# A change to a kernel

A Trainium2 kernel in Tile for eight cores. Each change is traced through the code before it is run; then its result is given, and at the end why.

## The reference

~~~python
import numpy as np
import jax
import jax.numpy as jnp
def _softmax(x, axis=-1):
    return jax.nn.softmax(x, axis=axis)
def _gelu(x):
    return jax.nn.gelu(x, approximate=True)
def _silu(x):
    return jax.nn.silu(x)
def _sigmoid(x):
    return jax.nn.sigmoid(x)
def _layernorm(x, axis=-1, eps=1e-05):
    m = jnp.mean(x, axis=axis, keepdims=True)
    v = jnp.var(x, axis=axis, keepdims=True)
    return (x - m) / jnp.sqrt(v + eps)
def _scatter_add(tgt, idx, src, axis=0):
    return tgt.at[idx].add(src)
def _segment_sum(src, seg, n):
    return jax.ops.segment_sum(src, seg, n)
kernel_name = 'mk_recurrent_d1_jaxref_r8_e9e358'
def setup_float32(seed: int=0):
    np.random.seed(seed)
    _w = jnp.asarray
    def _L0_attn_setup():
        import jax, jax.numpy as jnp
        import numpy as np
        D_MODEL = 128
        NUM_HEADS = 16
        HEAD_DIM = D_MODEL // NUM_HEADS
        WINDOW = 128
        SCALE = HEAD_DIM ** (-0.5)
        key = jax.random.key(0)
        ks = jax.random.split(key, 5)
        B, S = (2, 256)
        x = jax.random.normal(ks[0], (B, S, D_MODEL), dtype=jnp.float32)
        init = lambda k: jax.random.normal(k, (D_MODEL, D_MODEL), dtype=jnp.float32) * D_MODEL ** (-0.5)
        return {'x': x, 'Wq': init(ks[1]), 'Wk': init(ks[2]), 'Wv': init(ks[3]), 'Wo': init(ks[4])}
    _L0_attn_in = _L0_attn_setup()
    def _L0_ffn_setup():
        import jax, jax.numpy as jnp
        import numpy as np
        E, D, F = (8, 128, 512)
        B, S = (4, 256)
        def _layernorm(x, g, b, eps=1e-05):
            mu = jnp.mean(x, axis=-1, keepdims=True)
            var = jnp.var(x, axis=-1, keepdims=True)
            return (x - mu) * jax.lax.rsqrt(var + eps) * g + b
        key = jax.random.key(0)
        ks = jax.random.split(key, 5)
        return {'input_features': jax.random.normal(ks[0], (B, S, D), jnp.float32), 'centroids': jax.random.normal(ks[1], (E, D), jnp.float32) * 0.1, 'ln_g': jnp.ones((E, D), jnp.float32), 'ln_b': jnp.zeros((E, D), jnp.float32), 'w1': jax.random.normal(ks[2], (E, F, D), jnp.float32) * (1.0 / np.sqrt(D).astype(np.float32)), 'b1': jnp.zeros((E, F), jnp.float32), 'w2': jax.random.normal(ks[3], (E, D, F), jnp.float32) * (1.0 / np.sqrt(F).astype(np.float32)), 'b2': jnp.zeros((E, D), jnp.float32)}
    _L0_ffn_in = _L0_ffn_setup()
    _d = {'L0_attn_x': _L0_attn_in['x'], 'L0_attn_Wq': _L0_attn_in['Wq'], 'L0_attn_Wk': _L0_attn_in['Wk'], 'L0_attn_Wv': _L0_attn_in['Wv'], 'L0_attn_Wo': _L0_attn_in['Wo'], 'L0_ffn_centroids': _L0_ffn_in['centroids'], 'L0_ffn_ln_g': _L0_ffn_in['ln_g'], 'L0_ffn_ln_b': _L0_ffn_in['ln_b'], 'L0_ffn_w1': _L0_ffn_in['w1'], 'L0_ffn_b1': _L0_ffn_in['b1'], 'L0_ffn_w2': _L0_ffn_in['w2'], 'L0_ffn_b2': _L0_ffn_in['b2']}
    _x0 = _d['L0_attn_x']
    _d['L0_attn_x'] = jax.random.normal(jax.random.fold_in(jax.random.key(0), 1), (4, 512, 128), dtype=_x0.dtype)
    del _x0
    return _d
def reference_float32(L0_attn_x, L0_attn_Wq, L0_attn_Wk, L0_attn_Wv, L0_attn_Wo, L0_ffn_centroids, L0_ffn_ln_g, L0_ffn_ln_b, L0_ffn_w1, L0_ffn_b1, L0_ffn_w2, L0_ffn_b2):
    def _L0_attn_ref(x, Wq, Wk, Wv, Wo):
        import jax, jax.numpy as jnp
        import numpy as np
        D_MODEL = 128
        NUM_HEADS = 16
        HEAD_DIM = D_MODEL // NUM_HEADS
        WINDOW = 128
        SCALE = HEAD_DIM ** (-0.5)
        B, S, _ = x.shape
        def heads(W):
            return (x @ W.T).reshape(B, S, NUM_HEADS, HEAD_DIM).transpose(0, 2, 1, 3)
        q, k, v = (heads(Wq), heads(Wk), heads(Wv))
        attn = jnp.einsum('bhqd,bhkd->bhqk', q, k) * SCALE
        idx = jnp.arange(S)
        band = jnp.abs(idx[:, None] - idx[None, :]) <= WINDOW
        attn = jnp.where(band[None, None], attn, -jnp.inf)
        attn = jax.nn.softmax(attn, axis=-1)
        out = jnp.einsum('bhqk,bhkd->bhqd', attn, v)
        out = out.transpose(0, 2, 1, 3).reshape(B, S, D_MODEL)
        return out @ Wo.T
    def _L0_ffn_ref(input_features, centroids, ln_g, ln_b, w1, b1, w2, b2):
        import jax, jax.numpy as jnp
        import numpy as np
        E, D, F = (8, 128, 512)
        B, S = (4, 256)
        def _layernorm(x, g, b, eps=1e-05):
            mu = jnp.mean(x, axis=-1, keepdims=True)
            var = jnp.var(x, axis=-1, keepdims=True)
            return (x - mu) * jax.lax.rsqrt(var + eps) * g + b
        Bf, Sf, Df = input_features.shape
        x = input_features.reshape(-1, Df)
        aff = x @ centroids.T
        assign = jnp.argmax(aff, axis=1)
        order = jnp.argsort(assign)
        xs = x[order]
        es = assign[order]
        alpha = jax.nn.sigmoid(jnp.take_along_axis(aff[order], es[:, None], axis=1))
        nE = centroids.shape[0]
        y = jnp.zeros_like(xs)
        for e in range(nE):
            h = _layernorm(xs, ln_g[e], ln_b[e])
            h = jax.nn.relu(h @ w1[e].T + b1[e])
            ye = xs + h @ w2[e].T + b2[e]
            y = y + jnp.where((es == e)[:, None], ye, 0.0)
        out_sorted = alpha * y + (1.0 - alpha) * xs
        inv = jnp.argsort(order)
        return out_sorted[inv].reshape(Bf, Sf, Df)
    x = L0_attn_x
    xn = _layernorm(x, axis=-1)
    s = _L0_attn_ref(xn, L0_attn_Wq, L0_attn_Wk, L0_attn_Wv, L0_attn_Wo)
    g = _silu(_L0_ffn_ref(xn, L0_ffn_centroids, L0_ffn_ln_g, L0_ffn_ln_b, L0_ffn_w1, L0_ffn_b1, L0_ffn_w2, L0_ffn_b2))
    x = x + s * g
    return x
_drawn_inputs = setup_float32
def setup_float32(seed=0):
    import zlib
    import numpy as np
    out = dict(_drawn_inputs(seed))
    spreads = {'L0_ffn_ln_g': (1.0, 0.6),
     'L0_ffn_ln_b': (0.0, 0.8),
     'L0_ffn_b1': (0.0, 0.8),
     'L0_ffn_b2': (0.0, 0.8)}
    factors = {}
    for name, (base, spread) in spreads.items():
        noise = np.random.default_rng([zlib.crc32(name.encode()), seed]).standard_normal(out[name].shape)
        drawn = base * np.exp(spread * noise) if base else spread * noise
        out[name] = jnp.asarray(drawn.astype(out[name].dtype))
    for name, factor in factors.items():
        out[name] = (out[name] * factor).astype(out[name].dtype)
    return out
def setup_inputs():
    return {k: jnp.asarray(v).astype(jnp.bfloat16) for k, v in setup_float32(0).items()}
def reference(**inputs):
    out = reference_float32(**{k: v.astype(jnp.float32) for k, v in inputs.items()})
    return jax.tree.map(lambda v: v.astype(jnp.bfloat16), out)
~~~

## The kernel

This version passes the check below. Lines that stand in the diff are not repeated here, as marked.

~~~python
import numpy as np
import ml_dtypes
import concourse.bass as bass
from concourse import mybir
from concourse.libnrt import PhysicalAddress, logical_to_physical_core_id
from concourse.replica_groups import get_dma_mask_from_physical
from concourse.kernels.custom_comms.mesh import tile_mesh_allgather_device
BF = mybir.dt.bfloat16
F32 = mybir.dt.float32
U32 = mybir.dt.uint32
I32 = mybir.dt.int32
ALU = mybir.AluOpType
ACTF = mybir.ActivationFunctionType
AX = mybir.AxisListType
EPS = 1e-5
SCALE = 8.0 ** -0.5
BIG = 1e30
CAP = 64
SAFE = 64.0
GROUPS = [list(range(8))]
def input_shard_spec():
    all8 = ("core_a", "core_b", "hbm")
    return {
        "L0_attn_x": (("core_a", "core_b"), None, None),
        "L0_ffn_ln_g": (all8, None),
        "L0_ffn_ln_b": (all8, None),
        "L0_ffn_w1": (all8, None, None),
        "L0_ffn_b1": (all8, None),
        "L0_ffn_w2": (all8, None, None),
    }
def kernel(tc, ins, outs):
    nc = tc.nc
    x = ins["L0_attn_x"]
    out = outs[0]
    eye = np.eye(128, dtype=np.float32)
    k_np = np.zeros((128, 476), np.float32)
    k_np[:, 0:128] = eye
    k_np[:, 128:256] = eye[::-1]
    for p in range(128):
        k_np[p, 256 + (p // 8) % 4] = 1.0
    k_np[:, 260:268] = np.arange(8)
    k_np[:, 268:332] = np.arange(1, 65)
    k_np[:, 332:460] = np.triu(np.ones((128, 128)))
    for p in range(128):
        k_np[p, 460 + p // 8] = 1.0
    c_k = nc.inline_tensor(k_np.astype(ml_dtypes.bfloat16), name="c_const")
# ... lines 47 to 62 stand in the diff
        nc.scalar.dma_start(out=cid[:], in_=c_k[:, :])
        ident = cid[:, 0:128]
        iota64 = cid[:, 268:332]
        tri = cid[:, 332:460]
        heads = cid[:, 460:476]
        w1n = sb.tile([128, 4, 128], BF, name="w1n")
        nc.sync.dma_start(out=w1n[:].rearrange("p c d -> p (c d)"), in_=ins["L0_ffn_w1"][0].rearrange("(p c) d -> p (c d)", c=4))
        wnat = sb.tile([128, 4, 128], BF, name="wnat")
        nc.scalar.dma_start(out=wnat[:, 0, :], in_=ins["L0_attn_Wq"][:, :])
        w2n = sb.tile([128, 512], BF, name="w2n")
        nc.sync.dma_start(out=w2n[:], in_=ins["L0_ffn_w2"][0])
        nc.scalar.dma_start(out=wnat[:, 1, :], in_=ins["L0_attn_Wk"][:, :])
        nc.scalar.dma_start(out=wnat[:, 2, :], in_=ins["L0_attn_Wv"][:, :])
        nc.sync.dma_start(out=wnat[:, 3, :], in_=ins["L0_attn_Wo"][:, :])
        gb = sb.tile([128, 2], BF, name="gb")
        nc.gpsimd.dma_start(out=gb[:, 0:1], in_=ins["L0_ffn_ln_g"][0].rearrange("(p o) -> p o", o=1))
        nc.gpsimd.dma_start(out=gb[:, 1:2], in_=ins["L0_ffn_ln_b"][0].rearrange("(p o) -> p o", o=1))
        b1r = sb.tile([1, 512], BF, name="b1r")
        nc.gpsimd.dma_start(out=b1r[:], in_=ins["L0_ffn_b1"][:, :])
        cent = sb.tile([8, 128], BF, name="cent")
        nc.gpsimd.dma_start(out=cent[:], in_=ins["L0_ffn_centroids"][:, :])
        b2n = sb.tile([8, 128], BF, name="b2n")
        nc.gpsimd.dma_start(out=b2n[:], in_=ins["L0_ffn_b2"][:, :])
        E = mybir.EngineType
        order = tc.manual_schedule(engines={E.PE, E.Activation, E.DVE, E.Pool})
# ... lines 88 to 98 stand in the diff
        nc.sync.dma_start(out=xe[0:64, :], in_=x[0][bass.ds(sh * 384, 128), :].rearrange("(p t) d -> p (t d)", t=2))
        nc.sync.dma_start(out=xe[64:128, :], in_=x[0][bass.ds(sh * 128 + 128, 128), :].rearrange("(p t) d -> p (t d)", t=2))
        ones = sb.tile([128, 128], BF, name="ones")
        nc.vector.memset(ones[:], 1.0)
        on128 = sb.tile([1, 128], BF, name="on128")
# ... lines 104 to 109 stand in the diff
        xs = [xa, xb_, xc]
        st = sb.tile([128, 3, 6], F32, name="st")
        mv = sb.tile([128, 3, 2], F32, name="mv")
        for b in range(3):
            nc.vector.bn_stats(st[:, b, :], xs[b])
        for b in range(3):
            nc.vector.bn_aggr(mv[:, b, :], st[:, b, :])
        vv = sb.tile([128, 5], F32, name="vv")
        nc.vector.tensor_scalar_add(vv[:, 0:3], mv[:, :, 1], EPS)
        nc.vector.tensor_scalar(out=vv[:, 3:5], in0=mv[:, 0:2, 1], scalar1=1.0 + EPS, scalar2=EPS + EPS * EPS, op0=ALU.mult, op1=ALU.add)
        rr = sb.tile([128, 5], F32, name="rr")
        nc.scalar.activation(rr[:], vv[:], ACTF.Ln)
        nc.scalar.activation(rr[:], rr[:], ACTF.Exp, scale=-0.5)
        cf = sb.tile([128, 12], F32, name="cf")
# ... lines 124 to 194 stand in the diff
        nc.vector.tensor_copy(centT[:], aps[:, 768:776])
# ... lines 196 to 203 stand in the diff
        def keep_ge(ap, sign, n):
            nc.gpsimd.affine_select(out=ap, in_=ap, pattern=[[0, n], [-sign, 128]], base=0, channel_multiplier=sign,
# ... lines 206 to 225 stand in the diff
                    h = 4 * (2 * gp + gi) + m
                    pv(P, gi, 0, 0, 0, h)
                    pv(P, gi, 384, 1, 1, h)
# ... lines 229 to 277 stand in the diff
        def vcopy(vps):
            nc.vector.tensor_copy(vaug[:, :, :, 0:8], vps[:, 0:384].rearrange("p (b h c) -> p b h c", b=3, h=16))
        mx = sb.tile([128, 2, 8], F32, name="mx")
        mi = sb.tile([128, 2, 8], U32, name="mi")
        al = sb.tile([128, 2], F32, name="al")
        mif = sb.tile([128, 2], F32, name="mif")
        oneh = sb.tile([128, 2, 8], BF, name="oneh")
        wgt = sb.tile([128, 2, 8], BF, name="wgt")
        wgT = sb.tile([8, 256], BF, name="wgT")
        ra = sb.tile([128, 2], F32, name="ra")
        u1 = sb.tile([128, 2, 128], BF, name="u1")
        posm = sb.tile([128, 2, 8], BF, name="posm")
        sel = sb.tile([128, 2, 8, 64], BF, name="sel")
# ... lines 291 to 443 stand in the diff
            mm = sb.tile([128, 2, 16], F32, name="mm")
            nm = sb.tile([128, 2, 16], BF, name="nm")
# ... lines 446 to 452 stand in the diff
                nc.tensor.matmul(S[:, 1, 0:384], lhsT=qm[r, m, 128:256], rhs=kT[r, 0:384], start=True, stop=False, **mk)
                nc.tensor.matmul(S[:, 1, 0:128], lhsT=ident, rhs=nu[:], start=False, stop=False, **mk)
# ... lines 455 to 473 stand in the diff
            uT = sb.tile([128, 256], BF, name="uT")
            ng = sb.tile([128, 256], BF, name="ng")
            nc.vector.tensor_copy(uT[:], tp2[:, 0:256])
# ... lines 477 to 483 stand in the diff
                hL = wkp.tile([128, 4, 256], BF, name="P")
                nc.vector.tensor_scalar_max(hL[:], H[:], 0.0)
                for c in range(4):
                    for t in range(2):
                        nc.tensor.matmul(yps[:, t * 128:(t + 1) * 128], lhsT=hL[:, c, t:256:2], rhs=wall2[:, e, c * 128:(c + 1) * 128],
                                         start=False, stop=False, skip_group_check=True)
            gate()
            combine()
        with cond.Else():
            combine()
        order.__exit__(None, None, None)
        with tc.collective(replica_groups=GROUPS, shared_outs=[every[:]], sems=1, stream="out") as cc_:
            recv = cc_.sems[0]
            for arm in tc.SwitchCoreId([mybir.EngineType.Pool], n=512):
                rank = arm.logical % 8
                dst = PhysicalAddress.from_phys(
                    logical_to_physical_core_id(arm.logical - rank, arm.node_id_4), node_id=arm.node_id_4)
                if rank != 0:
                    mask = get_dma_mask_from_physical(arm.pa.phys, dst.phys)
                    for b in range(2):
                        d = 64 * (b ^ (rank & 1))
                        cc_.remote_dma(every[d:d + 64, rank - 1, :], res[64 * b:64 * b + 64, :], remote_sem=recv, dma_engine_mask=mask,
                                       pid=dst.pnc, routing_id=dst.rid)
                else:
                    cc_.wait_entry_barrier(synchronizes=[every[:]])
                    n_inc = 0
                    for r in range(1, 8):
                        src = logical_to_physical_core_id(arm.logical + r, arm.node_id_4)
                        n_inc += 2 * bin(get_dma_mask_from_physical(src, arm.pa.phys)).count("1")
                    cc_.wait_inc(recv, n_inc, acquire=[every[:]])
        orow = out[:, :, :].rearrange("a s d -> (a s) d").rearrange("(k p t) d -> p k (t d)", p=128, t=2)
        nc.scalar.dma_start(out=orow[:, 0, :], in_=res[:])
        nc.sync.dma_start(out=orow[:, 1:8, :], in_=every[:])
~~~

## The check

Each version is built for the chip and then run in the instruction-level simulator with its race detector on. The run must end, and the outputs must be finite and agree with the reference within bounds. A version can fail by a data race, a semaphore race, a deadlock, NaN or inf, wrong values, a read of memory that it has not written, or a refusal by the build. The simulator fills memory that was never written with NaN and refuses most reads of bytes that still belong to an earlier tile. Tile gives a tile its slot at its first write; tiles of one tag take their slots in the order in which the code first writes them, while other ready work may be reordered; a deadlock over slots is found when the kernel is built. The race detector takes semaphore waits and drains, with what follows from them, as order. Queue order serves between TensorE's matmuls and transposes, except in the row-tile case below; on another engine it does not order a compute instruction's write after an earlier compute instruction's read, whatever the distance. It also counts as data races, when nothing orders them, two engines on one PSUM bank and 32-partition quadrant, reads included; two matmuls from different row tiles of one tiling mode into one bank and quadrant; and two Pool instructions in which different Q7 cores both read or both write the same 16 partitions, the cores being counted from each operand's start partition. A wait on an engine's compute instruction covers its earlier compute instructions. Most reads of SBUF or PSUM bytes last written under another tensor's name are refused, padding included.

## Change 1, to the kernel above

~~~diff
--- before.py
+++ after.py
@@ -47,16 +47,14 @@
     nc.scalar.preload_act_table_set("natural_log_exp_and_others")
     with (
         tc.tile_pool(name="sb", bufs=1) as sb,
-        tc.tile_pool(name="wp", bufs=4) as wkp,
-        tc.tile_pool(name="wh", bufs=4) as wkh,
-        tc.psum_pool(name="pss", bufs=2) as pss,
-        tc.psum_pool(name="psh", bufs=2) as psh,
-        tc.psum_pool(name="acc", bufs=1) as acc,
+        tc.tile_pool(name="wp", bufs=10) as wkp,
+        tc.tile_pool(name="wh", bufs=2) as wkh,
+        tc.psum_pool(name="ps", bufs=1) as ps,
     ):
-        def stile(shape, dt, name):
-            return pss.tile(shape, dt, name=name, tag="s")
-        def htile(shape, dt, name):
-            return psh.tile(shape, dt, name=name, tag="h")
+        def pair(tag, shape, dt, name):
+            return ps.tile(shape, dt, name=name, tag=tag)
+        def bank(tag, shape, dt, name):
+            return ps.tile(shape, dt, name=name, tag=tag)
         x4 = sb.tile([128, 4, 128], BF, name="x4")
         nc.sync.dma_start(out=x4[:], in_=x[0].rearrange("(k p) d -> p k d", p=128))
         cid = sb.tile([128, 476], BF, name="cid")
@@ -88,11 +86,9 @@
         order.__enter__()
         zeros = sb.tile([128, 512], BF, name="zeros")
         nc.vector.memset(zeros[:], 0.0)
-        ops = acc.tile([128, 512], F32, name="ops")
-        yacc = acc.tile([128, 4, 128], F32, name="yacc")
-        yflat = yacc[:].rearrange("p q d -> p (q d)")
+        warm = bank("y", [128, 512], F32, "warm")
         for i in range(7):
-            nc.tensor.matmul(yflat, lhsT=zeros[:, 0:128], rhs=zeros[:], start=True, stop=True, skip_group_check=True)
+            nc.tensor.matmul(warm[:], lhsT=zeros[:, 0:128], rhs=zeros[:], start=True, stop=True, skip_group_check=True)
         vh = nc.vector.partition_id() % 2
         sh = nc.sync.partition_id() % 2
         xe = sb.tile([128, 256], BF, name="xe")
@@ -104,6 +100,8 @@
         nc.vector.memset(on128[:], 1.0 / 128.0)
         vaug = sb.tile([128, 3, 16, 9], BF, name="vaug")
         nc.vector.memset(vaug[:], 1.0)
+        every = sb.tile([128, 7, 256], BF, name="every")
+        nc.vector.memset(every[:], 0.0)
         xa = x4[:, bass.ds(vh * 3, 1), :].rearrange("p o d -> p (o d)")
         xb_ = x4[:, bass.ds(vh + 1, 1), :].rearrange("p o d -> p (o d)")
         xc = x4[:, bass.ds(2 - vh, 1), :].rearrange("p o d -> p (o d)")
@@ -124,71 +122,73 @@
         nc.vector.tensor_copy(cf[:], cid[:, 256:268])
         ij = sb.tile([128, 128], BF, name="ij")
         nc.vector.tensor_copy(ij[:], cid[:, bass.ds(vh * 128, 128)])
-        wps = htile([128, 1024], BF, "wps")
+        wps = pair("a", [128, 2048], BF, "wps")
         for c in range(4):
             nc.tensor.transpose(wps[:, c * 128:(c + 1) * 128], w1n[:, c, :], ident)
         w1t = sb.tile([128, 512], BF, name="w1t")
         nc.vector.tensor_copy(w1t[:], wps[:, 0:512])
+        aps = pair("b", [128, 2048], BF, "aps")
+        for i in range(2):
+            nc.tensor.transpose(aps[:, i * 128:(i + 1) * 128], wnat[:, i, :], ident)
         w2v = w2n[:].rearrange("d (p c) -> d c p", c=4)
         for c in range(4):
-            nc.tensor.transpose(wps[:, 512 + c * 128:512 + (c + 1) * 128], w2v[:, c, :], ident)
-        aps = htile([128, 1024], BF, "aps")
-        for i in range(2):
-            nc.tensor.transpose(aps[:, i * 128:(i + 1) * 128], wnat[:, i, :], ident)
+            nc.tensor.transpose(aps[:, 1024 + c * 128:1152 + c * 128], w2v[:, c, :], ident)
         wt = sb.tile([128, 3, 128], BF, name="wt")
         nc.scalar.preload_act_table_set("exp_and_others")
         z = sb.tile([128, 3, 128], BF, name="z")
-        zps = stile([128, 2048], BF, "zps")
+        zps = pair("c", [128, 2048], BF, "zps")
         for b in range(3):
             nc.vector.tensor_scalar(out=z[:, b, :], in0=xs[b], scalar1=mv[:, b, 0:1], scalar2=rr[:, b:b + 1], op0=ALU.subtract, op1=ALU.mult)
             nc.tensor.transpose(zps[:, b * 128:(b + 1) * 128], z[:, b, :], ij[:])
         nc.vector.tensor_copy(wt[:, 0:2, :].rearrange("p a b -> p (a b)"), aps[:, 0:256])
+        zr = sb.tile([128, 384], BF, name="zr")
+        nc.vector.tensor_copy(zr[:], zps[:, 0:384])
         rat = sb.tile([128, 2], F32, name="rat")
         nc.vector.reciprocal(rat[:], rr[:, 0:2])
         nc.vector.tensor_tensor(out=rat[:], in0=rat[:], in1=rr[:, 3:5], op=ALU.mult)
-        zr = sb.tile([128, 384], BF, name="zr")
-        nc.vector.tensor_copy(zr[:], zps[:, 0:384])
         gbf = sb.tile([128, 2], F32, name="gbf")
         nc.gpsimd.tensor_copy(gbf[:], gb[:])
         gn = sb.tile([128, 1], F32, name="gn")
         nc.gpsimd.tensor_scalar(out=gn[:], in0=gbf[:, 1:2], scalar1=gbf[:, 0:1], scalar2=1.0 / 128.0, op0=ALU.subtract, op1=ALU.mult)
         fold = sb.tile([128, 128], BF, name="fold")
         nc.gpsimd.tensor_scalar(out=fold[:], in0=ident, scalar1=gbf[:, 0:1], scalar2=gn[:], op0=ALU.mult, op1=ALU.add)
-        every = sb.tile([128, 7, 256], BF, name="every")
-        nc.gpsimd.memset(every[:], 0.0)
+        cz = sb.tile([128, 128], BF, name="cz")
+        nc.gpsimd.memset(cz[:], 0.0)
+        mneg = sb.tile([128, 256], BF, name="mneg")
+        nc.gpsimd.affine_select(out=mneg[:, 128:256], in_=cz[:], pattern=[[1, 128]], base=0, channel_multiplier=-1, compare_op=ALU.is_ge, fill=-BIG)
+        nc.gpsimd.affine_select(out=mneg[:, 0:128], in_=cz[:], pattern=[[-1, 128]], base=0, channel_multiplier=1, compare_op=ALU.is_ge, fill=-BIG)
         wsend1 = sb.tile([128, 512], BF, name="wsend1")
         wsend2 = sb.tile([128, 512], BF, name="wsend2")
-        nc.vector.tensor_copy(wsend2[:], wps[:, 512:1024])
-        qk = stile([128, 1024], F32, "qk")
-        nc.tensor.matmul(ops[:, 0:256], lhsT=wt[:, 0, :], rhs=zr[:, 0:256], start=True, stop=True)
-        nc.tensor.matmul(qk[:, 0:384], lhsT=wt[:, 1, :], rhs=zr[:], start=True, stop=True)
+        wf = pair("a", [128, 1024], F32, "wf")
+        nc.tensor.matmul(wf[:, 0:512], lhsT=fold[:], rhs=w1t[:], start=True, stop=False)
+        nc.tensor.matmul(wf[:, 0:512].rearrange("d (c p) -> d c p", c=4), lhsT=on128[:], rhs=b1r[:].rearrange("o (p c) -> o c p", c=4), start=False, stop=True)
+        nc.scalar.copy(wsend1[:], wf[:, 0:512])
+        nc.scalar.copy(wsend2[:], aps[:, 1024:1536])
+        wall1 = sb.tile([128, 8, 512], BF, name="wall1")
+        wall2 = sb.tile([128, 8, 512], BF, name="wall2")
+        coll = tc.collective(replica_groups=GROUPS, shared_outs=[wall1[:], wall2[:]], sems=2)
+        cw = coll.__enter__()
+        i1 = cw.remote_dma_broadcast_einops(wall1[:], wsend1[:], remote_sem=cw.sems[0], repeat="R p f -> S p R f")
+        i2 = cw.remote_dma_broadcast_einops(wall2[:], wsend2[:], remote_sem=cw.sems[1], repeat="R p f -> S p R f")
+        cw.wait_inc(cw.sems[0], i1, acquire=[wall1[:]])
+        cw.wait_inc(cw.sems[1], i2, acquire=[wall2[:]])
+        coll.__exit__(None, None, None)
+        qps = bank("o", [128, 512], F32, "qps")
+        kps = bank("y", [128, 512], F32, "kps")
+        nc.tensor.matmul(kps[:, 0:384], lhsT=wt[:, 1, :], rhs=zr[:], start=True, stop=True)
+        nc.tensor.matmul(qps[:, 0:256], lhsT=wt[:, 0, :], rhs=zr[:, 0:256], start=True, stop=True)
         kT = sb.tile([128, 384], BF, name="kT")
+        qb = sb.tile([128, 256], BF, name="qb")
         qm = sb.tile([128, 4, 256], BF, name="qm")
-        nc.scalar.copy(kT[:], qk[:, 0:384])
-        nc.vector.tensor_scalar(out=qm[:, 0, :], in0=ops[:, 0:256], scalar1=cf[:, 0:1], scalar2=None, op0=ALU.mult)
+        nc.scalar.copy(kT[:, 0:256], kps[:, 0:256])
+        nc.vector.tensor_scalar(out=qm[:, 0, :], in0=qps[:, 0:256], scalar1=cf[:, 0:1], scalar2=None, op0=ALU.mult)
+        nc.scalar.copy(kT[:, 256:384], kps[:, 256:384])
+        nc.scalar.copy(qb[:], qps[:, 0:256])
         for b in range(2):
             nc.tensor.transpose(aps[:, 512 + b * 128:640 + b * 128], z[:, b, :], ident)
         nc.tensor.transpose(aps[:, 768:776], cent[:], ident[0:8, 0:8])
         for i in range(2, 4):
             nc.tensor.transpose(aps[:, i * 128:(i + 1) * 128], wnat[:, i, :], ident)
-        wall1 = sb.tile([128, 8, 512], BF, name="wall1")
-        wall2 = sb.tile([128, 8, 512], BF, name="wall2")
-        sqq = sb.tile([128, 256], BF, name="sqq")
-        def fold_mm():
-            wf = htile([128, 512], F32, "wf")
-            nc.tensor.matmul(wf[:], lhsT=fold[:], rhs=w1t[:], start=True, stop=False)
-            nc.tensor.matmul(wf[:].rearrange("d (c p) -> d c p", c=4), lhsT=on128[:], rhs=b1r[:].rearrange("o (p c) -> o c p", c=4), start=False, stop=True)
-            return wf
-        coll = tc.collective(replica_groups=GROUPS, shared_outs=[wall1[:], wall2[:]], sems=2)
-        cw = coll.__enter__()
-        i2 = cw.remote_dma_broadcast_einops(wall2[:], wsend2[:], remote_sem=cw.sems[0], repeat="R p f -> S p R f")
-        def fold_copy(wf):
-            nc.scalar.copy(wsend1[:], wf[:])
-        def fold_send():
-            i1 = cw.remote_dma_broadcast_einops(wall1[:], wsend1[:], remote_sem=cw.sems[1], repeat="R p f -> S p R f")
-            cw.wait_inc(cw.sems[0], i2, acquire=[wall2[:]])
-            cw.wait_inc(cw.sems[1], i1, acquire=[wall1[:]])
-            coll.__exit__(None, None, None)
         zn = sb.tile([128, 256], BF, name="zn")
         nc.vector.tensor_copy(zn[:], aps[:, 512:768])
         centT = sb.tile([128, 8], BF, name="centT")
@@ -196,8 +196,8 @@
         nc.vector.tensor_copy(wt[:, 2, :], aps[:, 256:384])
         wot = sb.tile([128, 128], BF, name="wot")
         nc.vector.tensor_copy(wot[:], aps[:, 384:512])
-        nc.vector.tensor_tensor(out=qm[:, 1:4, :], in0=ops[:, 0:256].unsqueeze(1).to_broadcast([128, 3, 256]),
-                                in1=cf[:, 1:4].unsqueeze(2).to_broadcast([128, 3, 256]), op=ALU.mult)
+        def qmask(m):
+            nc.vector.tensor_scalar(out=qm[:, m, :], in0=qb[:], scalar1=cf[:, m:m + 1], scalar2=None, op0=ALU.mult)
         def pv(P, gi, c0, kb, qb, h):
             nc.tensor.matmul(ops[:, qb * 144 + h * 9:qb * 144 + h * 9 + 9], lhsT=P[:, gi, c0:c0 + 128], rhs=vaug[:, kb, h, :],
                              start=False, stop=False, skip_group_check=True)
@@ -206,20 +206,21 @@
                                     compare_op=ALU.is_ge, fill=0.0)
         def less_max(S, gi, c0, qb, h, nm):
             nc.tensor.matmul(S[:, gi, c0:c0 + 128], lhsT=nm[:, qb, h:h + 1].to_broadcast([128, 128]), rhs=ident, start=False, stop=True, skip_group_check=True)
-        def unit_ab(m, gp, last=False, nm=None):
-            S = stile([128, 2, 512], F32, "S")
+        def unit_ab(tag, m, gp, pe_mask=False, nm=None):
+            S = pair(tag, [128, 2, 512], F32, "S")
             for kb in range(2):
                 for gi in range(2):
                     r = slice(32 * (2 * gp + gi), 32 * (2 * gp + gi) + 32)
                     nc.tensor.matmul(S[:, gi, kb * 256:kb * 256 + 256], lhsT=kT[r, kb * 128:kb * 128 + 128], rhs=qm[r, m, :], start=True, stop=(nm is None), skip_group_check=True)
                     for qb in range(2 if nm is not None else 0):
                         less_max(S, gi, kb * 256 + qb * 128, qb, 4 * (2 * gp + gi) + m, nm)
+            if pe_mask:
+                for gi in range(2):
+                    nc.tensor.matmul(S[:, gi, 128:384], lhsT=ident, rhs=mneg[:], start=False, stop=True, skip_group_check=True)
             P = wkp.tile([128, 2, 512], BF, name="P")
             nc.scalar.activation(P[:], S[:], ACTF.Exp, scale=SCALE)
-            keep_ge(P[:, :, 128:256], 1, 2)
-            if last:
-                nc.vector.tensor_tensor(out=P[:, :, 256:384], in0=P[:, :, 256:384], in1=tri.unsqueeze(1).to_broadcast([128, 2, 128]), op=ALU.mult)
-            else:
+            if not pe_mask:
+                keep_ge(P[:, :, 128:256], 1, 2)
                 keep_ge(P[:, :, 256:384], -1, 2)
             def fin():
                 for gi in range(2):
@@ -229,49 +230,49 @@
                     pv(P, gi, 128, 0, 1, h)
                     pv(P, gi, 256, 1, 0, h)
             return fin
-        def unit_c(gp, nm=None):
-            S = stile([128, 2, 512], F32, "S")
+        def unit_c(tag, gp, pe_mask=False, nm=None):
+            S = pair(tag, [128, 2, 512], F32, "S")
             for m in range(4):
                 for gi in range(2):
                     r = slice(32 * (2 * gp + gi), 32 * (2 * gp + gi) + 32)
                     nc.tensor.matmul(S[:, gi, m * 128:m * 128 + 128], lhsT=kT[r, 256:384], rhs=qm[r, m, 128:256], start=True, stop=(nm is None), skip_group_check=True)
                     if nm is not None:
                         less_max(S, gi, m * 128, 1, 4 * (2 * gp + gi) + m, nm)
+            if pe_mask:
+                for gi in range(2):
+                    nc.tensor.matmul(S[:, gi, :].rearrange("p (m q) -> p m q", m=4), lhsT=ident, rhs=mneg[:, 128:256].unsqueeze(1).to_broadcast([128, 4, 128]), start=False, stop=True, skip_group_check=True)
             P = wkp.tile([128, 2, 512], BF, name="P")
             nc.scalar.activation(P[:], S[:], ACTF.Exp, scale=SCALE)
-            keep_ge(P[:].rearrange("p g (m q) -> p (g m) q", m=4), -1, 8)
+            if not pe_mask:
+                keep_ge(P[:].rearrange("p g (m q) -> p (g m) q", m=4), -1, 8)
             def fin():
                 for gi in range(2):
                     for m in range(4):
                         pv(P, gi, m * 128, 2, 1, 4 * (2 * gp + gi) + m)
             return fin
-        bad = sb.tile([128, 4], F32, name="bad")
+        bad = sb.tile([128, 2], F32, name="bad")
         badb = sb.tile([128, 2], BF, name="badb")
         flag = sb.tile([1, 1], I32, name="flag")
         sqk = sb.tile([128, 384], BF, name="sqk")
-        def bound_k():
-            nc.vector.tensor_tensor(out=sqk[:], in0=kT[:], in1=kT[:], op=ALU.mult)
-        def bound():
-            nks = htile([128, 512], F32, "nks")
-            nc.tensor.matmul(nks[0:16, 0:384], lhsT=heads, rhs=sqk[:], start=True, stop=True)
-            nqs = htile([128, 512], F32, "nqs")
-            nc.tensor.matmul(nqs[0:16, 0:256], lhsT=heads, rhs=sqq[:], start=True, stop=True)
-            nc.vector.tensor_reduce(out=bad[:, 2:3], in_=posm[:].rearrange("p b e -> p (b e)"), op=ALU.max, axis=AX.X)
-            nc.vector.tensor_scalar(out=badb[:, 1:2], in0=bad[:, 2:3], scalar1=CAP + 0.5, scalar2=None, op0=ALU.is_gt)
-            nc.vector.tensor_reduce(out=bad[0:16, 1:2], in_=nks[0:16, 0:384], op=ALU.max, axis=AX.X)
-            nc.vector.tensor_reduce(out=bad[0:16, 0:1], in_=nqs[0:16, 0:256], op=ALU.max, axis=AX.X)
-            nc.vector.tensor_tensor(out=bad[0:16, 3:4], in0=bad[0:16, 0:1], in1=bad[0:16, 1:2], op=ALU.mult)
-            nc.vector.tensor_scalar(out=badb[0:16, 0:1], in0=bad[0:16, 3:4], scalar1=(SAFE / SCALE) ** 2, scalar2=None, op0=ALU.is_gt)
-            return nqs
-        def decide(nqs):
-            nc.tensor.matmul(nqs[0:1, 256:257], lhsT=badb[0:16, 0:1], rhs=ones[0:16, 0:1], start=True, stop=False)
-            nc.tensor.matmul(nqs[0:1, 256:257], lhsT=badb[:, 1:2], rhs=ones[:, 0:1], start=False, stop=True)
-            nc.vector.tensor_scalar(out=flag[:], in0=nqs[0:1, 256:257], scalar1=0.5, scalar2=None, op0=ALU.is_gt)
-        def fill(n):
-            for _ in range(n):
-                nc.tensor.matmul(ops[:, 288:512], lhsT=zeros[:, 0:128], rhs=zeros[:, 0:224], start=False, stop=False, skip_group_check=True)
+        sqq = sb.tile([128, 256], BF, name="sqq")
+        def squares():
+            nc.gpsimd.tensor_tensor(out=sqk[:], in0=kT[:], in1=kT[:], op=ALU.mult)
+            nc.gpsimd.tensor_tensor(out=sqq[:], in0=qb[:], in1=qb[:], op=ALU.mult)
+        def bound_mm(aff):
+            for i, src in enumerate([sqk[:, 0:128], sqk[:, 128:256], sqk[:, 256:384], sqq[:, 0:128], sqq[:, 128:256]]):
+                nc.tensor.matmul(aff[:, 32 + 16 * i:48 + 16 * i], lhsT=src, rhs=heads, start=True, stop=True, skip_group_check=True)
+        def bound(aff):
+            nc.vector.tensor_reduce(out=bad[:, 0:1], in_=aff[:, 32:112], op=ALU.max, axis=AX.X)
+            nc.vector.tensor_reduce(out=bad[:, 1:2], in_=posm[:].rearrange("p b e -> p (b e)"), op=ALU.max, axis=AX.X)
+            nc.vector.tensor_scalar(out=badb[:, 0:1], in0=bad[:, 0:1], scalar1=SAFE / SCALE, scalar2=None, op0=ALU.is_gt)
+            nc.vector.tensor_scalar(out=badb[:, 1:2], in0=bad[:, 1:2], scalar1=CAP + 0.5, scalar2=None, op0=ALU.is_gt)
+        def decide_mm():
+            for i in range(2):
+                nc.tensor.matmul(ops[0:1, 510:511], lhsT=badb[:, i:i + 1], rhs=ones[:, 0:1], start=False, stop=(i == 1), skip_group_check=True)
+        def decide():
+            nc.vector.tensor_scalar(out=flag[:], in0=ops[0:1, 510:511], scalar1=0.5, scalar2=None, op0=ALU.is_gt)
         def vproj():
-            vps = htile([128, 512], F32, "vps")
+            vps = bank("o", [128, 512], F32, "vps")
             for b in range(3):
                 nc.tensor.matmul(vps[:, b * 128:(b + 1) * 128], lhsT=zr[:, b * 128:(b + 1) * 128], rhs=wt[:, 2, :], start=True, stop=True)
             return vps
@@ -291,153 +292,175 @@
         selT = sb.tile([128, 4, 2, 128], BF, name="selT")
         usl = sb.tile([128, 512], BF, name="usl")
         iota8 = cf[:, 4:12].unsqueeze(1).to_broadcast([128, 2, 8])
-        def route0():
-            aff = yflat
+        def aff_mm():
+            aff = bank("y", [128, 512], F32, "aff")
             for b in range(2):
                 nc.tensor.matmul(aff[:, b * 8:(b + 1) * 8], lhsT=zn[:, b * 128:(b + 1) * 128], rhs=centT[:], start=True, stop=True)
+            return aff
+        def route0(aff):
             for b in range(2):
                 nc.vector.max(mx[:, b, :], aff[:, b * 8:(b + 1) * 8])
             for b in range(2):
                 nc.vector.max_index(mi[:, b, :], mx[:, b, :], aff[:, b * 8:(b + 1) * 8])
             nc.vector.tensor_copy(mif[:], mi[:, :, 0])
             nc.vector.tensor_tensor(out=oneh[:], in0=iota8, in1=mif[:].unsqueeze(2).to_broadcast([128, 2, 8]), op=ALU.is_equal)
-            return aff
         def route1(aff):
             nc.tensor.matmul(aff[:, 16:24], lhsT=tri, rhs=oneh[:, 0, :], start=True, stop=True)
             nc.tensor.matmul(aff[:, 24:32], lhsT=ones[:], rhs=oneh[:, 0, :], start=True, stop=False)
             nc.tensor.matmul(aff[:, 24:32], lhsT=tri, rhs=oneh[:, 1, :], start=False, stop=True)
+        def route2(aff):
             nc.vector.tensor_tensor(out=posm[:], in0=aff[:, 16:32].rearrange("p (b e) -> p b e", b=2), in1=oneh[:], op=ALU.mult)
+        def route3():
+            nc.vector.tensor_scalar(out=al[:], in0=al[:], scalar1=0.5, scalar2=0.5, op0=ALU.mult, op1=ALU.add)
+            nc.vector.tensor_tensor(out=ra[:], in0=rat[:], in1=al[:], op=ALU.mult)
+            for b in range(2):
+                nc.gpsimd.tensor_scalar(out=u1[:, b, :], in0=z[:, b, :], scalar1=ra[:, b:b + 1], scalar2=al[:, b:b + 1], op0=ALU.mult, op1=ALU.add)
+        def route4():
             for b in range(2):
                 nc.vector.tensor_tensor(out=sel[:, b], in0=iota64.unsqueeze(1).to_broadcast([128, 8, 64]),
                                         in1=posm[:, b, :].unsqueeze(2).to_broadcast([128, 8, 64]), op=ALU.is_equal)
-        def route2():
-            nc.vector.tensor_scalar(out=al[:], in0=al[:], scalar1=0.5, scalar2=0.5, op0=ALU.mult, op1=ALU.add)
-            nc.vector.tensor_tensor(out=ra[:], in0=rat[:], in1=al[:], op=ALU.mult)
-            for b in range(2):
-                nc.gpsimd.tensor_scalar(out=u1[:, b, :], in0=z[:, b, :], scalar1=ra[:, b:b + 1], scalar2=al[:, b:b + 1], op0=ALU.mult, op1=ALU.add)
-            nc.vector.tensor_tensor(out=wgt[:], in0=oneh[:], in1=al[:].unsqueeze(2).to_broadcast([128, 2, 8]), op=ALU.mult)
-        def slots():
-            ups = htile([128, 512], F32, "ups")
+        def slots_mm():
+            ups = bank("y", [128, 512], F32, "ups")
             for b in range(2):
                 nc.tensor.matmul(ups[:], lhsT=u1[:, b, :], rhs=sel[:, b].rearrange("p e s -> p (e s)"), start=(b == 0), stop=(b == 1))
+            return ups
+        def slots(ups):
             nc.vector.tensor_copy(usl[:], ups[:])
-        def selt():
-            tps = htile([128, 4, 2, 128], BF, "tps")
+        def selt_mm():
+            tps = bank("y", [128, 4, 2, 128], BF, "tps")
             for q in range(4):
                 for b in range(2):
                     nc.tensor.transpose(tps[:, q, b, :], sel[:, b, 2 * q:2 * q + 2, :].rearrange("p e s -> p (e s)"), ident)
+            return tps
+        def selt(tps):
             nc.vector.tensor_copy(selT[:], tps[:])
-        def wgtt():
-            wgps = htile([128, 1024], BF, "wgps")
+        def wgtt_mm():
+            nc.vector.tensor_tensor(out=wgt[:], in0=oneh[:], in1=al[:].unsqueeze(2).to_broadcast([128, 2, 8]), op=ALU.mult)
+            wgps = bank("y", [128, 1024], BF, "wgps")
             for b in range(2):
                 nc.tensor.transpose(wgps[0:8, b * 128:(b + 1) * 128], wgt[:, b, :], ident)
+            return wgps
+        def wgtt(wgps):
             nc.vector.tensor_copy(wgT[:], wgps[0:8, 0:256])
-        def expert(c):
-            hp = htile([128, 512], F32, "hp")
-            for e in range(8):
-                nc.tensor.matmul(hp[:, e * 64:(e + 1) * 64], lhsT=wall1[:, e, c * 128:(c + 1) * 128], rhs=usl[:, e * 64:(e + 1) * 64], start=True, stop=True)
-            hT = wkh.tile([128, 512], BF, name="hT")
+        def expert1(tag, c):
+            hp = pair(tag, [128, 2, 512], F32, "hp")
+            for i in range(2):
+                for e in range(8):
+                    nc.tensor.matmul(hp[:, i, e * 64:(e + 1) * 64], lhsT=wall1[:, e, (c + i) * 128:(c + i + 1) * 128], rhs=usl[:, e * 64:(e + 1) * 64], start=True, stop=True)
+            return hp
+        def relu(hp):
+            hT = wkh.tile([128, 2, 512], BF, name="hT")
             nc.vector.tensor_scalar_max(hT[:], hp[:], 0.0)
-            def fin():
+            return hT
+        def expert2(hT, c):
+            for i in range(2):
                 for e in range(8):
                     o = 64 * (e % 2)
-                    nc.tensor.matmul(yacc[o:o + 64, e // 2, :], lhsT=hT[:, e * 64:(e + 1) * 64], rhs=wall2[:, e, c * 128:(c + 1) * 128],
+                    nc.tensor.matmul(yacc[o:o + 64, e // 2, :], lhsT=hT[:, i, e * 64:(e + 1) * 64], rhs=wall2[:, e, (c + i) * 128:(c + i + 1) * 128],
                                      start=False, stop=False, skip_group_check=True)
-            return fin
-        ov = ops[:, 0:288].rearrange("p (b h c) -> p b h c", b=2, h=16)
         rl = sb.tile([128, 2, 16], F32, name="rl")
         on = sb.tile([128, 2, 16, 8], BF, name="on")
         oT = sb.tile([128, 256], BF, name="oT")
+        ysl = sb.tile([128, 4, 128], BF, name="ysl")
+        th = sb.tile([128, 256], F32, name="th")
+        w = sb.tile([128, 256], F32, name="w")
+        gt = sb.tile([128, 256], F32, name="gt")
+        res = sb.tile([128, 256], BF, name="res")
         def normalize(half):
             hs = slice(8 * half, 8 * half + 8)
             nc.vector.reciprocal(rl[:, :, hs], ov[:, :, hs, 8])
             nc.vector.tensor_tensor(out=on[:, :, hs], in0=ov[:, :, hs, 0:8], in1=rl[:, :, hs].unsqueeze(3).to_broadcast([128, 2, 8, 8]), op=ALU.mult)
         def mix():
-            otps = stile([128, 2048], BF, "otps")
+            otps = pair("b", [128, 2048], BF, "otps")
             for b in range(2):
                 nc.tensor.transpose(otps[:, b * 128:(b + 1) * 128], on[:, b].rearrange("p h c -> p (h c)"), ij[:])
             nc.vector.tensor_copy(oT[:], otps[:, 0:256])
-        f0 = unit_ab(0, 0)
-        aff = route0()
-        nc.scalar.activation(al[:], mx[:, :, 0], ACTF.Tanh, scale=0.5)
-        nc.scalar.activation(sqq[:], ops[:, 0:256], ACTF.Square)
-        route2()
-        f1 = unit_ab(0, 1)
-        wf = fold_mm()
-        fold_copy(wf)
-        fold_send()
-        vps = vproj()
-        vcopy(vps)
-        f2 = unit_ab(1, 0)
-        nc.tensor.matmul(ops[:], lhsT=zeros[:, 0:128], rhs=zeros[:], start=True, stop=True, skip_group_check=True)
-        route1(aff)
-        f0()
-        f3 = unit_ab(2, 0)
-        f1()
-        f4 = unit_ab(3, 0)
-        slots()
-        f2()
-        f5 = unit_c(0)
-        selt()
-        bound_k()
-        f3()
-        f6 = unit_ab(1, 1)
-        wgtt()
-        nqs = bound()
-        f4()
-        f7 = unit_c(1)
-        nc.tensor.matmul(yflat, lhsT=zeros[:, 0:128], rhs=zeros[:], start=True, stop=True, skip_group_check=True)
-        f5()
-        f8 = unit_ab(2, 1)
-        decide(nqs)
-        normalize(0)
-        e0 = expert(0)
-        f6()
-        e1 = expert(1)
-        e0()
-        f9 = unit_ab(3, 1, True)
-        e2 = expert(2)
-        f7()
-        e1()
-        e3 = expert(3)
-        e2()
-        f8()
-        e3()
-        ysl = sb.tile([128, 4, 128], BF, name="ysl")
-        nc.vector.tensor_copy(ysl[:], yacc[:])
-        f9()
-        yps = htile([128, 512], F32, "yps")
-        for t in range(2):
-            y = yps[:, t * 128:(t + 1) * 128]
-            nc.tensor.matmul(y, lhsT=zn[:, t:256:2], rhs=ident, start=(t == 0), stop=False, skip_group_check=True)
-            nc.tensor.matmul(y, lhsT=wgT[:, t:256:2], rhs=b2n[:], start=False, stop=False, skip_group_check=True)
-            for q in range(4):
-                nc.tensor.matmul(y, lhsT=selT[:, q].rearrange("s b t -> s (b t)")[:, t:256:2], rhs=ysl[:, q, :], start=False, stop=(q == 3), skip_group_check=True)
-        th = sb.tile([128, 256], F32, name="th")
-        w = sb.tile([128, 256], F32, name="w")
-        sps = stile([128, 1024], F32, "sps")
+        def zero(t):
+            nc.tensor.matmul(t, lhsT=zeros[:, 0:128], rhs=zeros[:], start=True, stop=True, skip_group_check=True)
+        def y_mm():
+            for t in range(2):
+                y = yps[:, t * 128:(t + 1) * 128]
+                nc.tensor.matmul(y, lhsT=zn[:, t:256:2], rhs=ident, start=(t == 0), stop=False, skip_group_check=True)
+                nc.tensor.matmul(y, lhsT=wgT[:, t:256:2], rhs=b2n[:], start=False, stop=False, skip_group_check=True)
+                for q in range(4):
+                    nc.tensor.matmul(y, lhsT=selT[:, q].rearrange("s b t -> s (b t)")[:, t:256:2], rhs=ysl[:, q, :], start=False, stop=(q == 3), skip_group_check=True)
         def gate():
             nc.scalar.activation(th[:], yps[:, 0:256], ACTF.Tanh, scale=0.5)
             nc.vector.scalar_tensor_tensor(out=w[:], in0=th[:], scalar=1.0, in1=yps[:, 0:256], op0=ALU.add, op1=ALU.mult)
         def project():
             for t in range(2):
                 nc.tensor.matmul(sps[:, t * 128:(t + 1) * 128], lhsT=oT[:, t:256:2], rhs=wot[:], start=True, stop=True)
-        gt = sb.tile([128, 256], F32, name="gt")
-        res = sb.tile([128, 256], BF, name="res")
         def combine():
             nc.vector.scalar_tensor_tensor(out=gt[:], in0=sps[:, 0:256], scalar=0.5, in1=w[:], op0=ALU.mult, op1=ALU.mult)
             nc.vector.tensor_tensor(out=res[:], in0=gt[:], in1=xe[:], op=ALU.add)
+        squares()
+        f0 = unit_ab("a", 0, 0)
+        f1 = unit_ab("c", 0, 1)
+        aff = aff_mm()
+        vps = vproj()
+        qmask(1)
+        route0(aff)
+        vcopy(vps)
+        nc.scalar.activation(al[:], mx[:, :, 0], ACTF.Tanh, scale=0.5)
+        route1(aff)
+        bound_mm(aff)
+        f2 = unit_ab("b", 1, 0)
+        route2(aff)
+        route3()
+        ops = bank("o", [128, 512], F32, "ops")
+        ov = ops[:, 0:288].rearrange("p (b h c) -> p b h c", b=2, h=16)
+        zero(ops[:])
+        bound(aff)
+        route4()
+        f3 = unit_ab("a", 1, 1)
+        f0()
+        qmask(2)
+        f4 = unit_ab("c", 2, 0)
+        ups = slots_mm()
+        slots(ups)
+        f1()
+        f5 = unit_ab("b", 2, 1)
+        qmask(3)
+        tps = selt_mm()
+        selt(tps)
+        h0 = expert1("a", 0)
+        f2()
+        t0 = relu(h0)
+        f6 = unit_ab("c", 3, 0)
+        wgps = wgtt_mm()
+        wgtt(wgps)
+        f3()
+        yacc = bank("y", [128, 4, 128], F32, "yacc")
+        zero(yacc[:].rearrange("p q d -> p (q d)"))
+        f7 = unit_c("b", 0, True)
+        expert2(t0, 0)
+        f4()
+        f8 = unit_c("c", 1, True)
+        h2 = expert1("a", 2)
+        t2 = relu(h2)
+        f5()
+        f9 = unit_ab("b", 3, 1, True)
+        f6()
+        decide_mm()
+        decide()
+        expert2(t2, 2)
+        f7()
+        normalize(0)
+        nc.scalar.copy(ysl[:], yacc[:])
+        f8()
+        f9()
         normalize(1)
+        yps = bank("y", [128, 512], F32, "yps")
+        sps = pair("a", [128, 1024], F32, "sps")
+        y_mm()
         mix()
         gate()
         project()
         rv = nc.values_load(flag[0:1, 0:1], engines=(E.PE, E.Activation, E.DVE, E.Pool), min_val=0, max_val=1)
         with tc.If(rv > 0) as cond:
-            cz = sb.tile([128, 128], BF, name="cz")
             nl = sb.tile([128, 128], BF, name="nl")
             nu = sb.tile([128, 128], BF, name="nu")
             na = sb.tile([128, 128], BF, name="na")
-            nc.gpsimd.memset(cz[:], 0.0)
             nc.gpsimd.memset(na[:], -BIG)
             nc.gpsimd.affine_select(out=nl[:], in_=cz[:], pattern=[[-1, 128]], base=0, channel_multiplier=1, compare_op=ALU.is_ge, fill=-BIG)
             nc.gpsimd.affine_select(out=nu[:], in_=cz[:], pattern=[[1, 128]], base=0, channel_multiplier=-1, compare_op=ALU.is_ge, fill=-BIG)
@@ -446,7 +469,7 @@
             mk = dict(skip_group_check=True)
             for h in range(16):
                 m, r = h % 4, slice(32 * (h // 4), 32 * (h // 4) + 32)
-                S = stile([128, 2, 512], F32, "S")
+                S = pair("bc"[h % 2], [128, 2, 512], F32, "S")
                 nc.tensor.matmul(S[:, 0, 256:384], lhsT=ident, rhs=na[:], start=True, stop=True, **mk)
                 nc.tensor.matmul(S[:, 0, 0:256], lhsT=qm[r, m, 0:128], rhs=kT[r, 0:256], start=True, stop=False, **mk)
                 nc.tensor.matmul(S[:, 0, 128:256], lhsT=ident, rhs=nl[:], start=False, stop=True, **mk)
@@ -455,19 +478,19 @@
                 nc.tensor.matmul(S[:, 1, 256:384], lhsT=ident, rhs=nl[:], start=False, stop=True, **mk)
                 nc.vector.tensor_reduce(out=mm[:, :, h], in_=S[:, :, 0:384], op=ALU.max, axis=AX.X)
             nc.vector.tensor_scalar(out=nm[:], in0=mm[:], scalar1=-1.0, scalar2=None, op0=ALU.mult)
-            nc.tensor.matmul(ops[:], lhsT=zeros[:, 0:128], rhs=zeros[:], start=True, stop=True, skip_group_check=True)
+            zero(ops[:])
             for m in range(4):
                 for gp in range(2):
-                    unit_ab(m, gp, nm=nm)()
+                    unit_ab("bc"[gp], m, gp, nm=nm)()
             for gp in range(2):
-                unit_c(gp, nm=nm)()
+                unit_c("bc"[gp], gp, nm=nm)()
             normalize(0)
             normalize(1)
             mix()
             project()
             lost = sb.tile([128, 2, 8], BF, name="lost")
             nc.vector.tensor_scalar(out=lost[:], in0=posm[:], scalar1=CAP + 0.5, scalar2=None, op0=ALU.is_gt)
-            tp2 = stile([128, 2048], BF, "tp2")
+            tp2 = pair("b", [128, 2048], BF, "tp2")
             for b in range(2):
                 nc.tensor.transpose(tp2[:, b * 128:(b + 1) * 128], u1[:, b, :], ident)
                 nc.tensor.transpose(tp2[0:8, 256 + b * 128:384 + b * 128], lost[:, b, :], ident)
@@ -477,7 +500,7 @@
             nc.vector.memset(ng[:], 0.0)
             nc.vector.tensor_scalar(out=ng[0:8, :], in0=tp2[0:8, 256:512], scalar1=BIG, scalar2=BIG, op0=ALU.mult, op1=ALU.subtract)
             for e in range(8):
-                H = stile([128, 4, 256], F32, "H")
+                H = pair("bc"[e % 2], [128, 4, 256], F32, "H")
                 for c in range(4):
                     nc.tensor.matmul(H[:, c, :], lhsT=ident[:, e:e + 1].to_broadcast([128, 128]), rhs=ng[:], start=True, stop=False)
                     nc.tensor.matmul(H[:, c, :], lhsT=wall1[:, e, c * 128:(c + 1) * 128], rhs=uT[:], start=False, stop=True)
~~~

### Trace

1. The hunks, in order.
 - Pools: `wp` 4→10 buffers, `wh` 4→2; the three PSUM pools become one, `ps`, `bufs=1`, with tags a, b, c, o, y.
 - `ops` and `yacc` leave the top, and the warm-up matmuls write `warm` (tag y).
 - The `every` memset moves from Pool to VectorE.
 - `wps`, `aps`, `zps`, `wf`, `kps` and `qps` are retagged; w2 transposes go to `aps[:, 1024:1536]`; `cz` moves up from the fallback and `mneg` is new; both sends go out early; `qb` is new.
 - `qmask(m)` replaces the broadcast multiply.
 - `unit_ab` and `unit_c` take a tag and `pe_mask`, which adds `mneg` by matmul in place of the Pool selects.
 - Bound: squares on Pool, five small matmuls into `aff`, decision in `ops[0:1, 510:511]`.
 - Routing and experts are split into matmul and evacuation parts; expert chunks go in pairs.
 - The main order is rewritten, and the fallback uses tags b and c.

2. PSUM space. Tags a, b, c hold at most 4 KiB per partition ([2,512] F32, [2048] BF, [1024] F32), two banks each. Tags o and y hold 2 KiB, one bank each. That is 3·2+2 = 8 banks, exactly the eight per partition that the Trainium skill gives for PSUM. It fits. SBUF growth is small: ten `P` slots of 2 KiB replace four, and two `hT` of 2 KiB replace four of 1 KiB.

3. Can one slot per tag deadlock?
 - Tag a: `wps`, `wf`, S of f0, S of f3, h0, h2, `sps`. `w1t` is copied before `wf`; Exp of f0 precedes f3; `relu(h0)` precedes h2; `relu(h2)` precedes `sps`.
 - Tag b: `aps`, f2, f5, f7, f9, `otps`. The last `aps` read is the `wot` copy, written before f2.
 - Tag c: `zps`, f1, f4, f6, f8. `zr` is copied before f1.
 - Tag o: `qps`, `vps`, `ops`. `qb` and `qm[:,0]` are read first, and `vcopy(vps)` precedes `zero(ops[:])`.
 - Tag y: `warm`, `kps`, `aff`, `ups`, `tps`, `wgps`, `yacc`, `yps`. The last `aff` read is in `bound(aff)`, before `slots_mm()`; ScalarE copies `yacc` before `y_mm()`.
 Every last reader precedes the next writer in code order, and none needs the later tile. No cycle is found.

4. Are new operands written first? `qmask(1)` precedes f2, `qmask(2)` precedes f4, `qmask(3)` precedes f6; f7 and f8 use all four. `mneg` is written on Pool from `cz`, both halves, before f7. `sqk` and `sqq` come from `kT` and `qb`, SBUF operands, legal on Pool. `every` is zeroed by VectorE long before the collective that names it in `shared_outs`. `ops` is a closure variable first called through `f0()`, after its assignment. This closes.

5. Decision cell. `zero(ops[:])` writes 512 columns with `start=True`, so all bits are set and column 510 holds 0. `decide_mm` with `start=False` adds onto 0. `pv` touches columns 0 to 287 only and never uses `start=True`. Correct. VectorE reading that bank while TensorE adds to it is a same-bank pair within one tensor, which Tile serializes.

6. Is the head coverage right? Heads are 4·(2·gp+gi)+m. `normalize(0)` needs f0, f2, f4, f6, f7, all finished before it. `normalize(1)` needs f1, f3, f5, f8, f9, likewise. Expert chunks: `expert1` at c=0 and c=2 covers 0..3, and `expert2` matches. This closes.

7. Mask orientation. Columns 128:256 kept p−q≥0 by `keep_ge(..., 1, 2)`; `mneg[:, 0:128]` keeps p−j≥0. Columns 256:384 kept q−p≥0; `mneg[:, 128:256]` keeps j−p≥0. The values match, and exp(−1e30·SCALE) goes to 0.

8. Does the mask matmul add to the scores? It runs with `start=False`, so the bits decide. f9 is `unit_ab("b", 3, 1, True)`, and S[:, gi, :] is 512 fp32, one whole bank. Issue order for gi=0: kb=0 writes columns 0:256 with `start=True`, setting bits 0..255. Then kb=1 writes columns 256:512 with `start=True`. The Trainium skill's PSUM page says a `first_mm` matmul clears the bits of the whole 2 KiB bank on the quadrants written, whichever bytes it writes. M is 128, so all four quadrants are cleared and only bits 256..511 are set. The mask over 128:384 then overwrites columns 128:255 and adds on 256:383. Columns 128:255 hold 0 or −1e30 alone, so P there is 1 or 0 instead of exp(score).

9. `unit_c` by the same count, f7 and f8. For each gi, m=0 writes 0:128, m=1 128:256, m=2 256:384, m=3 384:512, each with `start=True` in one bank. After m=3 only bits 384..511 are set. The mask covers all 512 columns: m=0, 1, 2 are overwritten and only m=3 is added to. The scores of three heads in four, for key block 2 and query block 1, are lost.

10. Is the older `nm` path the same? There `less_max` follows each `start=True` immediately, before the next clears the bits, so it adds correctly. The mask instead comes after the loops. Nothing between them sets the lost bits again.

11. Can the fallback hide it? It recomputes all units with `pe_mask` false, but only if `flag` is 1. That needs a squared norm above SAFE/SCALE ≈ 181, where about 8 is typical, or an expert count above 64 where about 32 of 256 is typical. It is not expected to run.

12. Size. Scores have a spread near 1, so swapping exp(score) for 1 on about 64 of some 192 keys shifts `s` by roughly 0.05 against a size near 0.12, for half of the tokens. Everything stays finite, since the row sums use the same P. After multiplication by `g` the output error is a few hundredths on values near 1, far more than bf16 rounding of P; whether it exceeds the unstated bounds is the only doubt.

13. Weighing. Slots, space and ordering close. The overwritten scores in f7, f8 and f9 are certain on every schedule, since TensorE writes land in issue order, and no error is raised. The forecast is wrong values.

Verdict before the run: it gives wrong values (chance of passing: 9 in 100).

### Result

The version gave wrong values.

~~~text
AssertionError: relative error 3.193731e-02 > 2e-2
assert 0.03193731346762562 < 0.02
~~~

## Trying a fix

Steps 8 and 9 found this: the relative error 3.193731e-02 over 2e-2 is wrong scores in f7, f8 and f9. Each bank needs its written-bits kept until the `mneg` matmul, so only its first score matmul, `kb == 0` or `m == 0`, may carry `start=True`.

~~~diff
--- before.py
+++ after.py
@@ -212,5 +212,5 @@
                 for gi in range(2):
                     r = slice(32 * (2 * gp + gi), 32 * (2 * gp + gi) + 32)
-                    nc.tensor.matmul(S[:, gi, kb * 256:kb * 256 + 256], lhsT=kT[r, kb * 128:kb * 128 + 128], rhs=qm[r, m, :], start=True, stop=(nm is None), skip_group_check=True)
+                    nc.tensor.matmul(S[:, gi, kb * 256:kb * 256 + 256], lhsT=kT[r, kb * 128:kb * 128 + 128], rhs=qm[r, m, :], start=(kb == 0), stop=(nm is None), skip_group_check=True)
                     for qb in range(2 if nm is not None else 0):
                         less_max(S, gi, kb * 256 + qb * 128, qb, 4 * (2 * gp + gi) + m, nm)
@@ -236,5 +236,5 @@
                 for gi in range(2):
                     r = slice(32 * (2 * gp + gi), 32 * (2 * gp + gi) + 32)
-                    nc.tensor.matmul(S[:, gi, m * 128:m * 128 + 128], lhsT=kT[r, 256:384], rhs=qm[r, m, 128:256], start=True, stop=(nm is None), skip_group_check=True)
+                    nc.tensor.matmul(S[:, gi, m * 128:m * 128 + 128], lhsT=kT[r, 256:384], rhs=qm[r, m, 128:256], start=(m == 0), stop=(nm is None), skip_group_check=True)
                     if nm is not None:
                         less_max(S, gi, m * 128, 1, 4 * (2 * gp + gi) + m, nm)
~~~

The first matmul clears each bank's bits. Later ones write disjoint columns whose bits are clear, so they overwrite old data and set the bits. The mask then adds on every column it covers, and `less_max` still adds behind its own score matmul. Queue order keeps the sequence, and space and slots do not change. The remaining risk is a second value error or a race hidden behind the first message. Chance of passing: 88 in 100.

The patched version passed the check.

The run confirms that the two start flags were the whole value fault in the main path that the check's bounds can show; the patched version was not run on a chip. It cures the fault, adds no order and keeps the masks on TensorE. The flags also change the `nm` calls in the fallback, which the run is not shown to enter. The mask could instead follow each score matmul before the next clear, at the price of more matmuls.

## Why change 1 failed

The rule is on the Trainium skill's PSUM page: a matmul with `first_mm` clears the has_written bits of the whole 2 KiB bank on the quadrants it writes, and a later matmul without it overwrites where the bit is clear. The simulator follows those bits. Before the change `unit_ab` and `unit_c` masked `P` after Exp, so no mask matmul in them met columns whose bits a neighbour had cleared. By the same page a chip would give wrong numbers without an error.

The trace in hindsight. The forecast was right. Steps 8 and 9 decided it, and step 10 separates the `nm` path. The result settles the doubt left in step 12 about the bounds, and the patched version's pass bears out the count. Step 12's "some 192 keys" is false for the queries that are hit: by the `pv` calls, query block 1 keeps all 128 keys of block 1, 128−q of block 0 and q+1 of block 2, which is 257, while about 192 is the average for query block 0. Its "roughly 0.05 against a size near 0.12" is an estimate, not run. Step 11's claim that the fallback stays off rests on estimated typical values; the failing result is consistent with it. The wrong key count does not change the forecast.

To carry over. When a mask or any other term is added in PSUM by a matmul with `start=False` after several matmuls with `start=True` into one bank and quadrant, count which columns still have their written bits: only those written by the last `start=True` matmul there, or by a matmul after it, are added to, and the others are overwritten.
